# A change to a kernel

A Trainium2 kernel in Tile. Each change is traced through the code before it is run; then its result is given, and at the end why.

## The inputs

From the reference program:

~~~python
kernel_name = 'mk_xattn_ffn_d1_seqx_r4_aff8f9'
~~~

The reference program's inputs, by name, type and shape:

~~~text
x: float32 [4, 512, 512]
ctx_1024: float32 [4, 512, 256]
fside_BxSx2_0: float32 [4, 512, 2]
L0_xattn_Wq: float32 [512, 512]
L0_xattn_Wkv: float32 [256, 1024]
L0_xattn_Wout: float32 [512, 512]
L0_xattn_bout: float32 [512]
L0_ffn_w_fc: float32 [2048, 512]
L0_ffn_w_proj: float32 [512, 2048]
~~~

## The kernel

This version passes the check below.

~~~python
import math
from contextlib import ExitStack
import concourse.bass as bass
import concourse.tile as tile
from concourse import mybir
from concourse._compat import with_exitstack
from concourse.masks import make_identity
F32 = mybir.dt.float32
F32R = mybir.dt.float32r
AF = mybir.ActivationFunctionType
ALU = mybir.AluOpType
AX = mybir.AxisListType
P = 128
HD = 16
HP = 32
KS = 4 * HD
HG = 4
EPS_LN = 1e-5
EPS = 1e-6
Q_B = 128.0
ROPE_BASE = 10000.0
TWO_PI_HI = 6.28125
TWO_PI_LO = 2.0 * math.pi - 6.28125
ROUND = 1.5 * 2.0**23
SIN_MAX = 3.1415925
@with_exitstack
def xattn_ffn(
    ctx: ExitStack,
    tc: tile.TileContext,
    x: bass.AP,
    ctxT: bass.AP,
    pos: bass.AP,
    wq: bass.AP,
    wkv: bass.AP,
    wout: bass.AP,
    bout: bass.AP,
    wfcT: bass.AP,
    wprojT: bass.AP,
    out: bass.AP,
):
    nc = tc.nc
    B, S, D = x.shape
    C = ctxT.shape[1]
    F = wfcT.shape[1]
    NT = S // P
    NTT = B * NT
    KD, KC, KF = D // P, C // P, F // P
    NH = D // HD
    NG = NH // HG
    NS = 4
    NU = NT * HG // 2
    LEAD = 12
    FIRST = 10
    NES = 4
    VS = HD + 1
    FB = F // 512
    XH = 3
    RATE, RATE_END = 1.3, 1.1
    UB = 5
    PSUM = bass.MemoryType.PSUM
    const = ctx.enter_context(tc.tile_pool(name="const", bufs=1))
    big = ctx.enter_context(tc.tile_pool(name="big", bufs=1))
    small = ctx.enter_context(tc.tile_pool(name="small", bufs=4))
    dram = ctx.enter_context(tc.tile_pool(name="dram", bufs=1, space=bass.MemoryType.DRAM))
    x_sb = big.tile([P, NTT, D], F32, name="x_sb")
    wq_sb = big.tile([P, KD, D], F32, name="wq_sb", tag="w0")
    wkv_sb = big.tile([P, KC, 2 * D], F32, name="wkv_sb", tag="w1")
    wout_sb = big.tile([P, KD, D], F32, name="wout_sb")
    bout_sb = const.tile([P, D], F32, name="bout_sb")
    wfc_d = dram.tile([D, F], F32, name="wfc_d")
    wproj_d = dram.tile([F, D], F32, name="wproj_d")
    q_st, k_st = {}, {}
    q_d = [dram.tile([4 * D, S], F32, name=f"q_d{b}") for b in range(B)]
    k_d = [dram.tile([4 * D, S], F32, name=f"k_d{b}") for b in range(B)]
    av_d = [dram.tile([NG * P, S], F32, name=f"av_d{b}") for b in range(B)]
    rden_d = [dram.tile([NH, S], F32, name=f"rden_d{b}") for b in range(B)]
    trig_d = dram.tile([2, 2, HD // 2, B * S], F32, name="trig_d")
    attn = ExitStack()
    apool = attn.enter_context(tc.tile_pool(name="apool", bufs=2))
    ps_s = attn.enter_context(tc.tile_pool(name="ps_s", bufs=3, space=PSUM))
    ps_v = attn.enter_context(tc.tile_pool(name="ps_v", bufs=1, space=PSUM))
    ps_t = attn.enter_context(tc.tile_pool(name="ps_t", bufs=1, space=PSUM))
    ordered = {
        mybir.EngineType.PE,
        mybir.EngineType.DVE,
        mybir.EngineType.Activation,
        mybir.EngineType.SP,
        mybir.EngineType.Pool,
    }
    order = tc.manual_schedule(engines=ordered)
    order.__enter__()
    def load_x(b, t0=0, n=NT):
        nc.sync.dma_start(
            x_sb[:, b * NT + t0 : b * NT + t0 + n, :],
            x[b, t0 * P : (t0 + n) * P, :].rearrange("(t p) d -> p t d", p=P),
        )
    ctx_tiles = {}
    def load_ctx(b):
        ctx_tiles[b] = apool.tile([P, KC, S], F32, name=f"c_sb{b}", tag="c_sb", bufs=1)
        nc.sync.dma_start(ctx_tiles[b], ctxT[b].rearrange("(k p) s -> p k s", p=P))
    def load_columns(dst, w, c0, c1):
        nc.sync.dma_start(dst[:, :, c0:c1], w[:, c0:c1].rearrange("(k p) n -> p k n", p=P))
    TW = B * S // HD * 2
    trig_sb = apool.tile([P, 4, TW], F32, name="trig_sb", tag="es", bufs=NES)
    pos_sb = trig_sb[:, 0, :]
    load_x(0, 0, 1)
    for n in range(2):
        nc.scalar.dma_start(
            pos_sb[n * P // 2 : (n + 1) * P // 2, :],
            pos.rearrange("a (c w) -> a c w", w=TW)
            .unsqueeze(0)
            .to_broadcast([4, 2, B * S // TW, TW]),
        )
    for t in range(1, NT):
        load_x(0, t, 1)
    ctx_tiles[0] = apool.tile([P, KC, S], F32, name="c_sb0", tag="c_sb", bufs=1)
    nc.scalar.dma_start(ctx_tiles[0], ctxT[0].rearrange("(k p) s -> p k s", p=P))
    load_columns(wkv_sb, wkv, 0, P)
    load_columns(wq_sb, wq, 0, P)
    ident = const.tile([P, P], F32, name="ident")
    make_identity(nc, ident)
    ones = const.tile([P, P], F32, name="ones")
    nc.gpsimd.memset(ones, 1.0)
    mhalf = const.tile([P, NT], F32, name="mhalf")
    nc.gpsimd.memset(mhalf, -0.5)
    row = apool.tile([P, P], F32, name="row", tag="avs", bufs=1)
    r4 = row.rearrange("p (n i c) -> p n i c", n=2, i=4)
    for i in range(4):
        nc.gpsimd.memset(r4[:, :, i, :], ROPE_BASE ** (-i / 4.0))
    col = const.tile([P, 2], F32, name="col")
    nc.gpsimd.memset(col[0 : P // 2, 1:2], math.pi / 2)
    nc.gpsimd.memset(col[P // 2 : P, 1:2], 0.0)
    nc.vector.tensor_tensor(row, row, ident, ALU.mult)
    nc.vector.tensor_reduce(col[:, 0:1], row, AX.X, ALU.add)
    mparts = []
    for i in range(2):
        mp = apool.tile([P, NT, P], F32, name=f"mparts{i}", tag=f"mparts{i}", bufs=1)
        nc.gpsimd.memset(mp, 0.0)
        mparts.append(mp)
    sel_col = const.tile([P, 2], F32, name="sel_col")
    sel = const.tile([P, 2, P], F32R, name="sel")
    def make_sel():
        nc.vector.tensor_reduce(
            sel_col,
            ident.rearrange("p (h c) -> p h c", h=2)[:, :, 0:4].rearrange(
                "p h (l r) -> p r h l", r=2
            ),
            AX.XY,
            ALU.add,
        )
        for r in range(2):
            nc.vector.tensor_scalar(sel[:, r, :], ones, sel_col[:, r : r + 1], None, ALU.mult)
    VW = NH * VS + HD
    va = []
    for i in range(2):
        va_i = big.tile([P, NT, VW], F32, name=f"va{i}", tag=f"va{i}")
        nc.gpsimd.memset(va_i, 1.0)
        va.append(va_i)
    def rstd(var, scale, eps, n, name):
        r = small.tile([P, n], F32, name=name, tag=f"rstd{n}")
        nc.gpsimd.tensor_scalar(r, var, scale, eps, ALU.mult, ALU.add)
        nc.gpsimd.tensor_tensor(r, r, mhalf[:, :n], ALU.pow)
        return r
    trig = big.tile([P, 2, 2, S], F32, name="trig", tag="w5")
    def trig_tables():
        ang, turns, sines = (trig_sb[:, n, :] for n in range(1, 4))
        e = nc.vector
        e.tensor_scalar(ang, pos_sb, col[:, 0:1], col[:, 1:2], ALU.mult, ALU.add)
        e.tensor_scalar(turns, ang, 0.5 / math.pi, ROUND, ALU.mult, ALU.add)
        e.tensor_scalar(turns, turns, ROUND, None, ALU.subtract)
        for part in (TWO_PI_HI, TWO_PI_LO):
            e.scalar_tensor_tensor(ang, turns, -part, ang, ALU.mult, ALU.add)
        e.tensor_scalar(ang, ang, SIN_MAX, -SIN_MAX, ALU.min, ALU.max)
        half = P // 2
        nc.scalar.activation(sines, ang, AF.Sin)
        nc.scalar.activation(turns[half:, :], ang[half:, :], AF.Sin, scale=-1.0)
        for n, j, src in ((0, 0, sines), (0, 1, sines), (1, 0, turns), (1, 1, sines)):
            nc.sync.dma_start(
                trig_d[n, j].rearrange("r (c w) -> (r c) w", w=TW),
                src[n * half : (n + 1) * half, :],
            )
    def load_trig(b):
        for n in range(2):
            nc.sync.dma_start(
                trig[:, b % 2, n, :],
                trig_d[n]
                .rearrange("j r t -> (j r) t")[:, b * S : (b + 1) * S]
                .unsqueeze(0)
                .to_broadcast([P // HD, HD, S]),
            )
    later = {}, {}
    def put_off(k, f, end=0):
        later[end].setdefault(k, []).append(f)
    def run(k, end=0):
        for f in later[end].pop(k, []):
            f()
    def bank(name):
        if prologue[0]:
            return ps_s.tile([P, 2, S], F32, name=name, tag="s")[:, 0, :]
        return ps_t.tile([P, S], F32, name=name, tag="t")
    prologue = [True]
    norms = {}
    def norm1(b, t):
        if t == 0:
            norms[b] = [small.tile([P, NT, 2], F32, name=f"mv1_{b}", tag="mv1")]
        mv = norms[b][0]
        st = small.tile([P, 6], F32, name=f"st1_{b}_{t}", tag="st1")
        nc.vector.bn_stats(st, x_sb[:, b * NT + t, :])
        nc.vector.bn_aggr(mv[:, t, :], st)
        if t == NT - 1:
            norms[b].append(rstd(mv[:, :, 1], 1.0, EPS_LN, NT, f"r1_{b}"))
    xh, xT = {}, {}
    def normed(b, t):
        tt = b * NT + t
        mv, r = norms[b]
        xh[b, t] = apool.tile([P, D], F32, name=f"xh{tt}", tag="xh", bufs=XH)
        nc.vector.tensor_scalar(
            xh[b, t], x_sb[:, tt, :], mv[:, t, 0:1], r[:, t : t + 1], ALU.subtract, ALU.mult
        )
    def add_bias(b, t):
        nc.gpsimd.tensor_tensor(
            x_sb[:, b * NT + t, :], x_sb[:, b * NT + t, :], bout_sb, ALU.add
        )
    def product(p, w, x, start, stop):
        for j in range(P // HP):
            nc.tensor.matmul(
                p[j * HP : (j + 1) * HP, :],
                w[:, j * HP : (j + 1) * HP],
                x,
                start=start,
                stop=stop,
            )
    class Chore:
        def __init__(self, name, steps, step, post, cost=1.0, ready=0):
            self.name, self.steps, self.step, self.post = name, steps, step, post
            self.cost, self.ready, self.done = cost, ready, 0
        def go(self):
            if self.done == 0:
                self.p = bank(self.name)
            self.step(self.p, self.done)
            self.done += 1
            return self.done == self.steps
    def tokens(b, t, ready=0):
        def step(tp, _):
            if t == 0:
                xT[b] = big.tile([P, KD, S], F32, name=f"xT{b}", tag="w4")
            for k in range(KD):
                nc.tensor.transpose(
                    tp[:, k * P : (k + 1) * P], xh[b, t][:, k * P : (k + 1) * P], ident
                )
        def post(tp, k):
            put_off(
                k + 1,
                lambda: nc.scalar.copy(
                    xT[b][:, :, t * P : (t + 1) * P], tp.rearrange("p (k n) -> p k n", k=KD)
                ),
            )
            if b > 0 and t + XH < NT:
                put_off(k + 1, lambda: normed(b, t + XH), 1)
        return Chore(f"xtp{b}_{t}", 1, step, post, 0.7, ready)
    stored = set()
    SWAP = [(p // HD) * HD + (p + HD // 2) % HD for p in range(32)]
    def heads(b, n, what):
        name = f"{what}{b}_{n}"
        steps = KD if what == "q" else KC
        def step(p, k):
            src, w = (xT[b], wq_sb) if what == "q" else (ctx_tiles[b], wkv_sb)
            product(p, w[:, k, n * P : (n + 1) * P], src[:, k, :], k == 0, k == steps - 1)
        def post(p, k):
            e = nc.vector if prologue[0] else nc.gpsimd
            rot = apool.tile([P, S], F32, name=f"rot_{name}", tag="rot")
            oth = apool.tile([P, S], F32, name=f"oth_{name}", tag="oth")
            high = apool.tile([P, S], F32R, name=f"sh_{name}", tag="sh")
            low = apool.tile([P, S], F32, name=f"sl_{name}", tag="sl")
            dst = (q_d if what == "q" else k_d)[b][n * 4 * P : (n + 1) * 4 * P, :]
            rows = dst.rearrange("(p k) s -> k p s", k=4)
            def swap():
                nc.vector.stream_shuffle(oth, rot, SWAP)
                e.tensor_tensor(oth, oth, trig[:, b % 2, 1, :], ALU.mult)
                e.tensor_tensor(rot, rot, trig[:, b % 2, 0, :], ALU.mult)
                e.tensor_tensor(rot, rot, oth, ALU.add)
                if not prologue[0]:
                    e.tensor_copy(high, rot)
                    e.tensor_tensor(low, rot, high.bitcast(F32), ALU.subtract)
            def split():
                nc.scalar.copy(high, rot)
                e.tensor_tensor(low, rot, high.bitcast(F32), ALU.subtract)
            def store(part, blocks):
                for i in blocks:
                    nc.sync.dma_start(rows[i], part)
                if part is not high_f:
                    stored.add((b, n, what))
            high_f = high.bitcast(F32)
            hs, ls = ((0, 2), (1, 3)) if what == "q" else ((0, 1), (2, 3))
            put_off(k + 1, lambda: nc.scalar.copy(rot, p))
            put_off(k + 1, swap, 1)
            if prologue[0]:
                put_off(k + 1, split, 1)
            d = 1 if prologue[0] else 4
            put_off(k + d, lambda: store(high_f, hs), 1)
            put_off(k + d + (not prologue[0]), lambda: store(low, ls), 1)
        return Chore(f"{what}p{name}", steps, step, post)
    def values(b, t):
        def step(p, k):
            product(
                p,
                ctx_tiles[b][:, k, t * P : (t + 1) * P],
                wkv_sb[:, k, D : 2 * D],
                k == 0,
                k == KC - 1,
            )
        def post(p, k):
            put_off(
                k + 1,
                lambda: nc.scalar.copy(
                    va[b % 2][:, t, 0 : NH * VS].rearrange("p (h d) -> p h d", d=VS)[:, :, 0:HD],
                    p.rearrange("p (h d) -> p h d", d=HD),
                ),
            )
        return Chore(f"vp{b}_{t}", KC, step, post)
    def load_stacks(i):
        b, g = divmod(i, NG)
        r0 = g * HG * KS
        for n, st, d in (("k", k_st, k_d), ("q", q_st, q_d)):
            st[i] = big.tile([P, 2, S], F32R, name=f"{n}_st{i}", tag=f"{n}_st{i % NS}")
            nc.sync.dma_start(
                st[i].bitcast(F32),
                d[b][r0 : r0 + HG * KS, :].rearrange("(r p) s -> p r s", p=P),
            )
    half_rows = [slice(h * KS, (h + 1) * KS) for h in range(2)]
    mx = {}
    mrows = {}
    def logits(i, u):
        t, r = divmod(u, 2)
        lp = ps_s.tile([P, 2, S], F32, name=f"lp{i}_{u}", tag="s")
        for h, rows in enumerate(half_rows):
            nc.tensor.matmul(
                lp[:, h, :],
                q_st[i][rows, r, t * P : (t + 1) * P],
                k_st[i][rows, r, :],
                start=True,
                stop=True,
            )
        return lp
    def maxima(i, u, lp):
        t, r = divmod(u, 2)
        if u == 0:
            mx[i] = small.tile([P, NT, 2, 2], F32, name=f"mx{i}", tag="mx")
        nc.vector.tensor_reduce(mx[i][:, t, :, r], lp, AX.X, ALU.max, negate=True)
        if u == NU - 1:
            mp = mparts[i % 2].rearrange("p t (h c) -> p t h c", h=2)
            high = mp[:, :, :, 0:2]
            nc.vector.tensor_copy(high.bitcast(F32R), mx[i])
            nc.vector.tensor_tensor(
                mp[:, :, :, 2:4].bitcast(F32R), mx[i], high, ALU.subtract
            )
    def place_maxima(i):
        def step(tp, _):
            for t in range(NT):
                nc.tensor.transpose(tp[:, t * P : (t + 1) * P], mparts[i % 2][:, t, :], ident)
        def post(tp, k):
            mrows[i] = apool.tile([P, S], F32R, name=f"mrows{i}", tag="mrows")
            put_off(k + 1, lambda: nc.scalar.copy(mrows[i], tp))
        return Chore(f"mtp{i}", 1, step, post, 0.7)
    def exponentials(i, u):
        c, r = divmod(u, 2)
        sp = ps_s.tile([P, 2, S], F32, name=f"sp{i}_{u}", tag="s")
        for h, rows in enumerate(half_rows):
            nc.tensor.matmul(
                sp[:, h, :],
                k_st[i][rows, r, c * P : (c + 1) * P],
                q_st[i][rows, r, :],
                start=True,
                stop=False,
            )
        for h, rows in enumerate(half_rows):
            nc.tensor.matmul(
                sp[:, h, :], sel[rows, r, :], mrows[i][rows, :], start=False, stop=True
            )
        es = apool.tile([P, 2, S], F32, name=f"es{i}_{u}", tag="es", bufs=NES)
        nc.scalar.activation(es, sp, AF.Exp, scale=1.0 / math.sqrt(HD))
        return es
    def weigh(i, c, es, av):
        b, g = divmod(i, NG)
        for r in range(2):
            for h in range(2):
                j = 2 * r + h
                v0 = (g * HG + j) * VS
                nc.tensor.matmul(
                    av[j * HP : (j + 1) * HP, :],
                    va[b % 2][:, c, v0 : v0 + HP],
                    es[r][:, h, :],
                    start=c == 0,
                    stop=c == NT - 1,
                )
    aT = {}
    def attended(i, av, k):
        b, g = divmod(i, NG)
        n = g // 2
        avs = apool.tile([P, S], F32, name=f"avs{i}", tag="avs", bufs=1)
        nc.scalar.copy(avs, av)
        nc.sync.dma_start(av_d[b][g * P : (g + 1) * P, :], avs)
        if g == 0:
            aT[b] = big.tile([P, KD, S], F32, name=f"aT{b}", tag="aT", bufs=2)
        if g % 2 == 0:
            return
        rows = av_d[b][n * 2 * P : (n + 1) * 2 * P, :].rearrange("(h r) s -> h r s", r=HP)
        W = 2 * HG * S // P
        den = small.tile([P, W], F32, name=f"den{i}", tag="den", bufs=2)
        rec = rden_d[b][n * 2 * HG : (n + 1) * 2 * HG, :]
        def fetch():
            nc.sync.dma_start(den, rows[:, HD, :].rearrange("h (q w) -> h q w", w=W))
            nc.sync.dma_start(aT[b][:, n, :], rows[:, 0:HD, :])
        def invert():
            nc.vector.reciprocal(den, den)
            nc.sync.dma_start(rec.rearrange("h (q w) -> (h q) w", w=W), den)
        def spread():
            rb = big.tile([P, S], F32, name=f"rb{i}", tag="rb")
            nc.sync.dma_start(rb, rec.unsqueeze(1).to_broadcast([2 * HG, HD, S]))
            nc.gpsimd.tensor_tensor(aT[b][:, n, :], aT[b][:, n, :], rb, ALU.mult)
        put_off(k + 2, fetch, 1)
        put_off(k + 6, invert, 1)
        put_off(k + 7, spread, 1)
    def projected(b, t, ready=0):
        def step(p, k):
            product(
                p,
                aT[b][:, k, t * P : (t + 1) * P],
                wout_sb[:, k, :],
                k == 0,
                k == KD - 1,
            )
        tt = b * NT + t
        def post(p, k):
            put_off(
                k + 1, lambda: nc.vector.tensor_tensor(x_sb[:, tt, :], p, x_sb[:, tt, :], ALU.add)
            )
        return Chore(f"op{b}_{t}", KD, step, post, 1.0, ready)
    NW = F // P
    wsums = const.tile([P, 2 * NW], F32, name="wsums")
    gam_fc = const.tile([P, 3], F32, name="gam_fc")
    gam_pr = const.tile([P, 3], F32, name="gam_pr")
    def chunk(c):
        if c < NW:
            k, n = divmod(c, FB)
            rows, cols = slice(k * P, (k + 1) * P), slice(n * 512, (n + 1) * 512)
            return wfcT[rows, cols], wfc_d[rows, cols], gam_fc
        rows = slice((c - NW) * P, (c - NW + 1) * P)
        return wprojT[rows, :], wproj_d[rows, :], gam_pr
    def sum_chunk(c, k):
        w = apool.tile([P, D], F32, name=f"wm{c}", tag="wch", bufs=4)
        nc.sync.dma_start(w, chunk(c)[0])
        put_off(
            k + 4,
            lambda: nc.vector.tensor_reduce(
                wsums[:, c : c + 1], w, AX.X, ALU.add, apply_absolute_value=True
            ),
            1,
        )
    def sign_chunk(c, k):
        w = apool.tile([P, D], F32, name=f"ws{c}", tag="wch", bufs=4)
        src, dst, gam = chunk(c)
        nc.sync.dma_start(w, src)
        low = apool.tile([P, D], F32, name=f"low{c}", tag="low", bufs=1)
        def signs():
            nc.vector.scalar_tensor_tensor(w, w, gam[:, 1:2], low, ALU.is_gt, ALU.subtract)
        put_off(k + 2, lambda: nc.gpsimd.tensor_scalar(low, w, gam[:, 2:3], None, ALU.is_lt), 1)
        put_off(k + 5, signs, 1)
        put_off(k + 6, lambda: nc.sync.dma_start(dst, w), 1)
    def mean_abs(layer, gam):
        total = small.tile([P, 1], F32, name=f"total{layer}", tag="total")
        nc.vector.tensor_reduce(
            total, wsums[:, layer * NW : (layer + 1) * NW], AX.X, ALU.add
        )
        def step(gp, _):
            nc.tensor.matmul(gp[:, 0:1], ones, total, start=True, stop=True)
        def post(gp, k):
            def f():
                nc.vector.tensor_scalar(gam[:, 0:1], gp[:, 0:1], 1.0 / (F * D), None, ALU.mult)
                nc.vector.tensor_scalar(gam[:, 1:2], gam[:, 0:1], EPS, 0.5, ALU.add, ALU.mult)
                nc.vector.tensor_scalar(gam[:, 2:3], gam[:, 1:2], -1.0, None, ALU.mult)
            put_off(k + 1, f)
        return Chore(f"gp{layer}", 1, step, post, 0.3)
    wproj_sb = {}
    def load_second(i):
        for n in "kq":
            f = len(wproj_sb)
            w = big.tile([P, 2, D], F32R, name=f"wproj{f}", tag=f"{n}_st{i % NS}")
            nc.sync.dma_start(
                w.bitcast(F32),
                wproj_d[f * P : (f + 2) * P, :].rearrange("(k p) n -> p k n", p=P),
            )
            for k in range(2):
                wproj_sb[f + k] = w[:, k, :]
    mv1, f1, dT = {}, {}, {}
    def stats(i):
        st = small.tile([P, 6], F32, name=f"st2_{i}", tag="st2")
        mv1[i] = small.tile([P, 2], F32, name=f"mv2_{i}", tag="mv2")
        nc.vector.bn_stats(st, x_sb[:, i, :])
        nc.vector.bn_aggr(mv1[i], st)
        f1[i] = rstd(mv1[i][:, 1:2], 1.0 + EPS, EPS * EPS_LN, 1, f"r_a{i}")
    def prepare(i, pool, tag, bufs=2):
        d = pool.tile([P, D], F32, name=f"d{i}", tag=tag, bufs=bufs)
        nc.vector.tensor_scalar(
            d, x_sb[:, i, :], mv1[i][:, 0:1], f1[i], ALU.subtract, ALU.mult
        )
        return d
    def first_T(i, d, tp):
        b, t = divmod(i, NT)
        if t == 0:
            dT[b] = (
                big.tile([P, KD, S], F32R, name=f"dTh{b}", tag="aT", bufs=2),
                big.tile([P, KD, S], F32R, name=f"dTl{b}", tag=f"va{b % 2}"),
            )
        for k in range(KD):
            nc.tensor.transpose(tp[:, k, :], d[:, k * P : (k + 1) * P], ident)
        def split():
            high, low = (x[:, :, t * P : (t + 1) * P] for x in dT[b])
            nc.scalar.copy(high, tp)
            nc.vector.tensor_tensor(low, tp, high.bitcast(F32), ALU.subtract)
        return split
    def first_chore(t, ready):
        split = []
        def step(p, _):
            split.append(first_T(t, first_d.pop(t), p.rearrange("p (k n) -> p k n", k=KD)))
        return Chore(f"tp_d{t}", 1, step, lambda p, k: put_off(k + 1, split[0]), 0.7, ready)
    n_groups = B * NG
    n_units = n_groups * NU
    k0 = -1000
    def chore(c):
        nonlocal k0
        while not c.go():
            pass
        c.post(c.p, k0)
        k0 += 1
        run(k0)
        run(k0, 1)
    trig_tables()
    for t in range(NT):
        norm1(0, t)
    load_trig(0)
    load_columns(wkv_sb, wkv, D, 2 * D)
    load_columns(wkv_sb, wkv, P, D)
    load_columns(wq_sb, wq, P, D)
    for t in range(XH):
        normed(0, t)
    prologue[0] = False
    first_keys = heads(0, 0, "k")
    while not first_keys.go():
        pass
    prologue[0] = True
    for t in range(NT):
        chore(tokens(0, t))
        if t + XH < NT:
            normed(0, t + XH)
    first_keys.post(first_keys.p, k0)
    chore(heads(0, 0, "q"))
    load_stacks(0)
    load_stacks(1)
    for what in "kq":
        chore(heads(0, 1, what))
    make_sel()
    load_x(1)
    nc.sync.dma_start(bout_sb, bout.to_broadcast([P, D]))
    prologue[0] = False
    lps = {}
    fill = [values(0, t) for t in range(NT)]
    for n in range(FIRST + 1):
        k0 += 1
        run(k0)
        if n < FIRST:
            lps[n] = logits(*divmod(n, NU))
        if n > 0:
            maxima(*divmod(n - 1, NU), lps.pop(n - 1))
        run(k0, 1)
        if fill:
            if fill[0].go():
                fill[0].post(fill[0].p, k0)
                fill.pop(0)
        if n == NU + 1:
            c = place_maxima(0)
            c.go()
            c.post(c.p, k0)
    assert not fill
    nc.sync.dma_start(wout_sb, wout.rearrange("(k p) n -> p k n", p=P))
    k0 += 1
    for d in later:
        for k in sorted(d):
            d.setdefault(max(k - k0, 0), []).extend(d.pop(k))
    stream = []
    done = FIRST
    for s in range(n_units):
        stream.append(("s", s))
        lead = LEAD + 1 if s < n_units - 3 * NU else LEAD + 3
        for _ in range(2):
            if done < min(s + lead, n_units):
                stream.append(("l", done))
                done += 1
    bursts = [stream[j : j + 3] for j in range(0, len(stream), 3)]
    burst_of = {x: k for k, burst in enumerate(bursts) for x in burst}
    def when(i, u=0):
        return burst_of["s", i * NU + u]
    def prepared(b, ready):
        yield [tokens(b, t, ready) for t in range(NT)] + [
            heads(b, n, w) for n in range(2) for w in "kq"
        ] + [values(b, t) for t in range(NT)]
        yield [heads(b, 2, w) for w in "kq"]
        yield [heads(b, 3, w) for w in "kq"]
    def projections(b):
        return [projected(b, t, when((b + 1) * NG + 2, 4)) for t in range(NT)]
    queue = [heads(0, n, w) for n in (2, 3) for w in "kq"]
    queue += sum(prepared(1, when(2)), [])
    a, c2, c3 = prepared(2, when(NG))
    op = projections(0)
    queue += a + op[:2] + c2 + op[2:] + c3
    a, c2, c3 = prepared(3, when(2 * NG))
    queue += a + projections(1) + c2 + c3
    n_prep = len(queue)
    queue += projections(2)
    queue += [first_chore(t, when(n_groups - 2, 2 * t + 1) + 1) for t in range(NT)]
    n_queue = len(queue)
    loads_behind = {
        f"kpk{b}_3": lambda b=b: (load_ctx(b + 1), load_trig(b + 1)) for b in range(B - 1)
    }
    wanted = []
    urgent = []
    due = []
    av, es, first_d = {}, {}, {}
    open_chore = None
    credit = 0.0
    for k, burst in enumerate(bursts):
        run(k)
        for kind, s in burst:
            i, u = divmod(s, NU)
            if kind == "l":
                lp = logits(i, u)
                maxima(i, u, lp)
                if u == NU - 1:
                    urgent.append((k + 1, place_maxima(i)))
                continue
            b, g = divmod(i, NG)
            if i == 0 and u in (2, 5):
                wanted.append(2 + u // 4)
            if u == 6 and 4 <= i + 3 < n_groups:
                wanted.append(i + 3)
            while wanted and {(wanted[0] // NG, wanted[0] % NG // 2, w) for w in "kq"} <= stored:
                load_stacks(wanted.pop(0))
            if i in (0, 4) and u == 0:
                load_x(2 + i // 4)
            if u % 2 == 0 and (b == 0 and g == 0 or b < 2 and g == 5):
                norm1(b + 1 + (g > 0), u // 2)
            if u % 2 == 0 and u // 2 < XH and (b == 0 and g == 1 or b < 2 and g == 7):
                normed(b + 1 + (g > 1), u // 2)
            if g == 5 and u % 2 == 0:
                add_bias(b, u // 2)
            if u in (2, 6):
                c = 2 * i + u // 4
                if c < 2 * NW:
                    sum_chunk(c, k)
                c -= 18
                if 0 <= c < 2 * NW:
                    sign_chunk(c, k)
            if u == 6 and i in (8, 16):
                urgent.append((k, mean_abs(i // 8 - 1, (gam_fc, gam_pr)[i // 8 - 1])))
            if b == B - 1:
                if g >= NG - NS and u == NU - 1:
                    load_second(i)
                if g == 4 and u == 0:
                    wfc_sb = []
                    for n, tag in enumerate(("w0", "w1", "w4", "w5")):
                        wfc_sb.append(big.tile([P, F], F32R, name=f"wfc{n}", tag=tag))
                        nc.sync.dma_start(wfc_sb[n].bitcast(F32), wfc_d[n * P : (n + 1) * P, :])
                if g == 5 and u < NT:
                    stats(u)
                if g == 6 and u % 2 == 0:
                    first_d[u // 2] = prepare(u // 2, apool, "xh", XH)
            es[u] = exponentials(i, u)
            if u % 2:
                due.append((k + 1, i, u // 2, (es[u - 1], es[u])))
        run(k, 1)
        while due and due[0][0] <= k:
            _, j, c, e = due.pop(0)
            if c == 0:
                av[j] = ps_v.tile([P, S], F32, name=f"av{j}", tag="v")
            weigh(j, c, e, av[j])
            if c == NT - 1:
                put_off(k + 1, lambda j=j, k=k: attended(j, av.pop(j), k + 1))
        credit = min(credit + (RATE if n_queue - len(queue) < n_prep else RATE_END), 3.0)
        used_bank = False
        next_urgent = urgent[0][0] if urgent else 10**6
        g_next = min(
            (burst_of["l", j * NU + NU - 1] + 1
             for j in range(n_groups)
             if ("l", j * NU + NU - 1) in burst_of and burst_of["l", j * NU + NU - 1] + 1 >= k),
            default=10**6,
        )
        next_urgent = min(next_urgent, g_next)
        while True:
            if open_chore is None:
                if urgent and urgent[0][0] <= k:
                    if used_bank:
                        break
                    open_chore = urgent.pop(0)[1]
                    open_chore.urgent = True
                elif queue and queue[0].ready <= k and not used_bank and credit >= queue[0].cost:
                    c = queue[0]
                    if next_urgent <= k or c.steps > 2.2 * (next_urgent - k):
                        break
                    open_chore = queue.pop(0)
                    open_chore.urgent = False
                else:
                    break
            left = open_chore.steps - open_chore.done
            must = open_chore.urgent or next_urgent - k <= 1
            if not must and credit < open_chore.cost:
                break
            credit -= open_chore.cost
            if open_chore.go():
                if open_chore.name in loads_behind:
                    put_off(k + 1, loads_behind[open_chore.name], 1)
                open_chore.post(open_chore.p, k)
                open_chore = None
                used_bank = True
    assert not queue and not urgent and open_chore is None, (len(queue), len(urgent))
    for _, j, c, e in due:
        weigh(j, c, e, av[j])
    left = sorted(later[0].keys() | later[1].keys())
    attended(n_groups - 1, av.pop(n_groups - 1), left[-1])
    for k in left:
        run(k)
        run(k, 1)
    nc.scalar.activation(small.tile([P, 1], F32, name="gelu_1", tag="gelu_1"), ones[:, 0:1], AF.Gelu)
    left = sorted(later[1])
    run(left[0], 1)
    order.__exit__(None, None, None)
    attn.close()
    fpool = ctx.enter_context(tc.tile_pool(name="fpool", bufs=2))
    ps_h = ctx.enter_context(tc.tile_pool(name="ps_h", bufs=2, space=PSUM))
    ps_o = ctx.enter_context(tc.tile_pool(name="ps_o", bufs=1, space=PSUM))
    ps_x = ctx.enter_context(tc.tile_pool(name="ps_x", bufs=1, space=PSUM))
    ps_m = ctx.enter_context(tc.tile_pool(name="ps_m", bufs=1, space=PSUM))
    ones_r = fpool.tile([P, P], F32R, name="ones_r", bufs=1)
    wsum = fpool.tile([P, D], F32, name="wsum", bufs=1)
    hid, parts, acc, fin, outs, opre = {}, {}, {}, {}, {}, {}
    def xbank(name):
        return ps_x.tile([P, KD, P], F32, name=name, tag="x")
    def first(b, f):
        hp = ps_h.tile([P, S], F32, name=f"hp{b}_{f}", tag="h")
        for k in range(KD):
            for half in range(2):
                nc.tensor.matmul(
                    hp,
                    wfc_sb[k][:, f * P : (f + 1) * P],
                    dT[b][half][:, k, :],
                    start=half == 0 and k == 0,
                    stop=half == 1 and k == KD - 1,
                )
        hid[b, f] = fpool.tile([P, S], F32, name=f"h{b}_{f}", tag="h", bufs=3)
        nc.scalar.activation(hid[b, f], hp, AF.Gelu, scale=gam_fc[:, 0:1])
    def split(b, f):
        x = hid.pop((b, f))
        high = fpool.tile([P, S], F32R, name=f"hh{b}_{f}", tag="hh", bufs=UB)
        nc.scalar.copy(high, x)
        low = fpool.tile([P, S], F32R, name=f"hl{b}_{f}", tag="hl", bufs=UB)
        if f == 0:
            acc[b] = [
                fpool.tile([P, S], F32, name=f"acc{n}{b}", tag=f"acc{n}") for n in range(2)
            ]
            nc.scalar.activation(acc[b][1], x, AF.Square)
            nc.vector.tensor_tensor(low, x, high.bitcast(F32), ALU.subtract)
            acc[b].append(x)
        else:
            sq = fpool.tile([P, S], F32, name=f"sq{b}_{f}", tag="sq")
            nc.scalar.activation(sq, x, AF.Square)
            old = acc[b].pop() if f == 1 else acc[b][0]
            nc.vector.tensor_tensor(acc[b][0], old, x, ALU.add)
            nc.vector.tensor_tensor(low, x, high.bitcast(F32), ALU.subtract)
            nc.vector.tensor_tensor(acc[b][1], acc[b][1], sq, ALU.add)
        parts[b, f] = (high, low)
    def second(b, f, t):
        if f == 0 and t == 0:
            outs[b] = [
                ps_o.tile([P, D], F32, name=f"fp{b}_{i}", tag=f"o{i}") for i in range(NT)
            ]
        for half in range(2):
            nc.tensor.matmul(
                outs[b][t],
                parts[b, f][half][:, t * P : (t + 1) * P],
                wproj_sb[f],
                start=half == 0 and f == 0,
                stop=half == 1 and f == KF - 1,
            )
    def column_sums():
        p = ps_m.tile([P, D], F32, name="wsp", tag="m")
        for f in range(KF):
            nc.tensor.matmul(p, ones_r, wproj_sb[f], start=f == 0, stop=f == KF - 1)
        nc.scalar.copy(wsum, p)
    def totals(b):
        p = ps_m.tile([P, 2, NT], F32, name=f"tot{b}", tag="m")
        for n in range(2):
            for t in range(NT):
                nc.tensor.matmul(
                    p[:, n, t : t + 1],
                    acc[b][n][:, t * P : (t + 1) * P],
                    ones[:, 0:1],
                    start=True,
                    stop=True,
                )
        m = small.tile([P, 3, NT], F32, name=f"m{b}", tag="m")
        nc.vector.tensor_scalar(m[:, 0, :], p[:, 0, :], -1.0 / F, None, ALU.mult)
        nc.vector.tensor_scalar(m[:, 1, :], p[:, 1, :], 1.0 / F, None, ALU.mult)
        nc.gpsimd.tensor_tensor(m[:, 2, :], m[:, 0, :], m[:, 0, :], ALU.mult)
        nc.gpsimd.tensor_tensor(m[:, 1, :], m[:, 1, :], m[:, 2, :], ALU.subtract)
        nc.gpsimd.tensor_scalar(m[:, 1, :], m[:, 1, :], 0.0, None, ALU.max)
        r = rstd(m[:, 1, :], 1.0, EPS, NT, f"r_b{b}")
        nc.gpsimd.tensor_tensor(r, r, gam4, ALU.mult)
        fin[b] = (m, r)
    def centered(b, t):
        o = fpool.tile([P, D], F32, name=f"o{b}_{t}", tag="o", bufs=4)
        nc.vector.scalar_tensor_tensor(
            o, wsum, fin[b][0][:, 0, t : t + 1], outs[b][t], ALU.mult, ALU.add
        )
        opre[b, t] = o
    def finish(b, t):
        o = opre.pop((b, t))
        nc.vector.scalar_tensor_tensor(
            o, o, fin[b][1][:, t : t + 1], x_sb[:, b * NT + t, :], ALU.mult, ALU.add
        )
        nc.sync.dma_start(out[b, t * P : (t + 1) * P, :], o)
    ordered = {mybir.EngineType.PE, mybir.EngineType.DVE, mybir.EngineType.Activation}
    with tc.manual_schedule(engines=ordered):
        gam4 = small.tile([P, NT], F32, name="gam4", tag="gam4")
        nc.gpsimd.tensor_scalar(gam4, ones[:, 0:NT], gam_pr[:, 0:1], None, ALU.mult)
        steps = [(b, f) for b in range(B) for f in range(KF)]
        todo = list(steps)
        after = {}
        ds = {}
        hold = 0
        def behind(n, f):
            after.setdefault(n, []).append(f)
        for n, s in enumerate(left[1:]):
            behind(2 + n, lambda s=s: run(s, 1))
        for n in range(len(steps) + 4):
            on = n < len(steps)
            if on:
                b, f = steps[n]
                first(b, f)
                split(b, f)
                if f == KF - 1 and b + 1 < B:
                    behind(n + 1, lambda b=b: totals(b))
            if on and b == 0 and 6 <= f < 6 + NT:
                t = f - 6
                p = xbank(f"op{B - 1}_{t}").rearrange("p k n -> p (k n)")
                for k in range(KD):
                    nc.tensor.matmul(
                        p,
                        aT[B - 1][:, k, t * P : (t + 1) * P],
                        wout_sb[:, k, :],
                        start=k == 0,
                        stop=k == KD - 1,
                    )
                i = (B - 1) * NT + t
                nc.vector.tensor_tensor(x_sb[:, i, :], p, x_sb[:, i, :], ALU.add)
            if on and b + 1 < B:
                at = (10, 11, 13, 14) if b == 0 else (6, 9, 12, 14)
                for t in range(NT):
                    i = (b + 1) * NT + t
                    if f == at[t] - 4:
                        stats(i)
                    elif f == at[t] - 2:
                        ds[i] = prepare(i, fpool, "d")
                    elif f == at[t]:
                        first_T(i, ds.pop(i), xbank(f"tp_d{i}"))()
            if n == 3:
                nc.vector.tensor_copy(ones_r, ones)
            if n == 7:
                column_sums()
            count = 0
            while todo and count < 2 and n >= hold:
                sb, sf = todo[0]
                m = sb * KF + sf
                if on and n - m < 2:
                    break
                if sb == B - 1 and sf >= KF - 2:
                    break
                todo.pop(0)
                count += 1
                for t in range(NT):
                    second(sb, sf, t)
                if sf == KF - 1:
                    hold = n + 3
                    for t in range(NT):
                        behind(n, lambda b=sb, t=t: centered(b, t))
                        behind(n + 1 + t, lambda b=sb, t=t: finish(b, t))
                    break
            for x in after.pop(n, []):
                x()
            if not on and len(todo) == 2:
                break
        for n in sorted(after):
            for x in after[n]:
                x()
        for t in range(NT):
            for sb, sf in todo:
                second(sb, sf, t)
            if t == 0:
                totals(B - 1)
            centered(B - 1, t)
            if t > 0:
                finish(B - 1, t - 1)
        finish(B - 1, NT - 1)
def kernel(
    x,
    ctx_1024,
    fside_BxSx2_0,
    L0_xattn_Wq,
    L0_xattn_Wkv,
    L0_xattn_Wout,
    L0_xattn_bout,
    L0_ffn_w_fc,
    L0_ffn_w_proj,
):
    import numpy as np
    import concourse.bacc as bacc
    from concourse.bass_utils import run_bass_kernel_spmd
    D = np.shape(x)[-1]
    def by_pair(w):
        w = np.asarray(w)
        w = w.reshape(w.shape[0], D // HD, 2, 4, 2).transpose(0, 1, 4, 3, 2)
        return w.reshape(w.shape[0], D)
    wkv = np.asarray(L0_xattn_Wkv)
    arrays = {
        "x": np.asarray(x),
        "ctxT": np.asarray(ctx_1024).transpose(0, 2, 1),
        "pos": np.asarray(fside_BxSx2_0).reshape(-1, 2).T,
        "wq": by_pair(L0_xattn_Wq),
        "wkv": np.concatenate([by_pair(wkv[:, :D]), wkv[:, D:]], axis=1),
        "wout": np.asarray(L0_xattn_Wout),
        "bout": np.asarray(L0_xattn_bout).reshape(1, D),
        "wfcT": np.asarray(L0_ffn_w_fc).T,
        "wprojT": np.asarray(L0_ffn_w_proj).T,
    }
    arrays = {f"in_{k}": np.ascontiguousarray(a) for k, a in arrays.items()}
    nc = bacc.Bacc("TRN2", target_bir_lowering=False, num_devices=1)
    args = [
        nc.dram_tensor(k, a.shape, mybir.dt.from_np(a.dtype), kind="ExternalInput").ap()
        for k, a in arrays.items()
    ]
    args.append(nc.dram_tensor("out", np.shape(x), F32, kind="ExternalOutput").ap())
    with tile.TileContext(nc) as tc:
        xattn_ffn(tc, *args)
    r = run_bass_kernel_spmd(nc, [arrays], core_ids=[0])
    return r.results[0]["out"]
~~~

## The check

Each version is built for the chip and then run in the instruction-level simulator with its race detector on. The run must end, and the outputs must be finite and agree with the reference within bounds. A version can fail by a data race, a semaphore race, a deadlock, NaN or inf, wrong values, a read of memory that it has not written, or a refusal by the build. The simulator fills memory that was never written with NaN and refuses most reads of bytes that still belong to an earlier tile. Tile gives a tile its slot at its first write; tiles of one tag take their slots in the order in which the code first writes them, while other ready work may be reordered; a deadlock over slots is found when the kernel is built. The race detector takes semaphore waits and drains, with what follows from them, as order. Queue order serves between TensorE's matmuls and transposes, except in the row-tile case below; on another engine it does not order a compute instruction's write after an earlier compute instruction's read, whatever the distance. It also counts as data races, when nothing orders them, two engines on one PSUM bank and 32-partition quadrant, reads included; two matmuls from different row tiles of one tiling mode into one bank and quadrant; and two Pool instructions in which different Q7 cores both read or both write the same 16 partitions, the cores being counted from each operand's start partition. A wait on an engine's compute instruction covers its earlier compute instructions. Most reads of SBUF or PSUM bytes last written under another tensor's name are refused, padding included.

## Change 1, to the kernel above

~~~diff
--- before.py
+++ after.py
@@ -49,7 +49,7 @@
     NG = NH // HG
     NS = 4
     NU = NT * HG // 2
-    LEAD = 12
+    LEAD = 14
     FIRST = 10
     NES = 4
     VS = HD + 1
@@ -240,24 +240,23 @@
             self.step(self.p, self.done)
             self.done += 1
             return self.done == self.steps
-    def tokens(b, t, ready=0):
-        def step(tp, _):
-            if t == 0:
-                xT[b] = big.tile([P, KD, S], F32, name=f"xT{b}", tag="w4")
-            for k in range(KD):
+    half_rows = [slice(h * KS, (h + 1) * KS) for h in range(2)]
+    def transposed(name, tiles):
+        tp = ps_s.tile([P, 2, S], F32, name=name, tag="s")
+        for n, x in enumerate(tiles):
+            for h, rows in enumerate(half_rows):
                 nc.tensor.transpose(
-                    tp[:, k * P : (k + 1) * P], xh[b, t][:, k * P : (k + 1) * P], ident
+                    tp[:, h, n * KS : (n + 1) * KS], x[rows, :], ident[rows, rows]
                 )
-        def post(tp, k):
-            put_off(
-                k + 1,
-                lambda: nc.scalar.copy(
-                    xT[b][:, :, t * P : (t + 1) * P], tp.rearrange("p (k n) -> p k n", k=KD)
-                ),
-            )
-            if b > 0 and t + XH < NT:
-                put_off(k + 1, lambda: normed(b, t + XH), 1)
-        return Chore(f"xtp{b}_{t}", 1, step, post, 0.7, ready)
+        return tp[:, :, 0 : len(tiles) * KS].rearrange("p h (n j) -> p h n j", j=KS)
+    def by_half(x):
+        return x.rearrange("p n (h j) -> p h n j", h=2)
+    def tokens(b, t):
+        if t == 0:
+            xT[b] = big.tile([P, KD, S], F32, name=f"xT{b}", tag="w4")
+        x = xh[b, t]
+        tp = transposed(f"xtp{b}_{t}", [x[:, k * P : (k + 1) * P] for k in range(KD)])
+        nc.scalar.copy(by_half(xT[b][:, :, t * P : (t + 1) * P]), tp)
     stored = set()
     SWAP = [(p // HD) * HD + (p + HD // 2) % HD for p in range(32)]
     def heads(b, n, what):
@@ -327,7 +326,6 @@
                 st[i].bitcast(F32),
                 d[b][r0 : r0 + HG * KS, :].rearrange("(r p) s -> p r s", p=P),
             )
-    half_rows = [slice(h * KS, (h + 1) * KS) for h in range(2)]
     mx = {}
     mrows = {}
     def logits(i, u):
@@ -355,13 +353,9 @@
                 mp[:, :, :, 2:4].bitcast(F32R), mx[i], high, ALU.subtract
             )
     def place_maxima(i):
-        def step(tp, _):
-            for t in range(NT):
-                nc.tensor.transpose(tp[:, t * P : (t + 1) * P], mparts[i % 2][:, t, :], ident)
-        def post(tp, k):
-            mrows[i] = apool.tile([P, S], F32R, name=f"mrows{i}", tag="mrows")
-            put_off(k + 1, lambda: nc.scalar.copy(mrows[i], tp))
-        return Chore(f"mtp{i}", 1, step, post, 0.7)
+        mrows[i] = apool.tile([P, S], F32R, name=f"mrows{i}", tag="mrows")
+        tp = transposed(f"mtp{i}", [mparts[i % 2][:, t, :] for t in range(NT)])
+        nc.scalar.copy(by_half(mrows[i].rearrange("p (t n) -> p t n", t=NT)), tp)
     def exponentials(i, u):
         c, r = divmod(u, 2)
         sp = ps_s.tile([P, 2, S], F32, name=f"sp{i}_{u}", tag="s")
@@ -512,18 +506,16 @@
                 big.tile([P, KD, S], F32R, name=f"dTh{b}", tag="aT", bufs=2),
                 big.tile([P, KD, S], F32R, name=f"dTl{b}", tag=f"va{b % 2}"),
             )
-        for k in range(KD):
-            nc.tensor.transpose(tp[:, k, :], d[:, k * P : (k + 1) * P], ident)
-        def split():
-            high, low = (x[:, :, t * P : (t + 1) * P] for x in dT[b])
-            nc.scalar.copy(high, tp)
-            nc.vector.tensor_tensor(low, tp, high.bitcast(F32), ALU.subtract)
-        return split
-    def first_chore(t, ready):
-        split = []
-        def step(p, _):
-            split.append(first_T(t, first_d.pop(t), p.rearrange("p (k n) -> p k n", k=KD)))
-        return Chore(f"tp_d{t}", 1, step, lambda p, k: put_off(k + 1, split[0]), 0.7, ready)
+        high, low = (x[:, :, t * P : (t + 1) * P] for x in dT[b])
+        tiles = [d[:, k * P : (k + 1) * P] for k in range(KD)]
+        if tp is None:
+            tp = transposed(f"tp_d{i}", tiles)
+            high, low = by_half(high), by_half(low)
+        else:
+            for k in range(KD):
+                nc.tensor.transpose(tp[:, k, :], tiles[k], ident)
+        nc.scalar.copy(high, tp)
+        nc.vector.tensor_tensor(low, tp, high.bitcast(F32), ALU.subtract)
     n_groups = B * NG
     n_units = n_groups * NU
     k0 = -1000
@@ -550,7 +542,7 @@
         pass
     prologue[0] = True
     for t in range(NT):
-        chore(tokens(0, t))
+        tokens(0, t)
         if t + XH < NT:
             normed(0, t + XH)
     first_keys.post(first_keys.p, k0)
@@ -578,9 +570,7 @@
                 fill[0].post(fill[0].p, k0)
                 fill.pop(0)
         if n == NU + 1:
-            c = place_maxima(0)
-            c.go()
-            c.post(c.p, k0)
+            place_maxima(0)
     assert not fill
     nc.sync.dma_start(wout_sb, wout.rearrange("(k p) n -> p k n", p=P))
     k0 += 1
@@ -600,10 +590,12 @@
     burst_of = {x: k for k, burst in enumerate(bursts) for x in burst}
     def when(i, u=0):
         return burst_of["s", i * NU + u]
+    first_queries = {}
     def prepared(b, ready):
-        yield [tokens(b, t, ready) for t in range(NT)] + [
-            heads(b, n, w) for n in range(2) for w in "kq"
-        ] + [values(b, t) for t in range(NT)]
+        qs = [heads(b, 0, "k")] + [values(b, t) for t in range(3)] + [heads(b, 0, "q")]
+        qs[0].ready = ready
+        first_queries[b] = qs[-1]
+        yield qs + [values(b, 3), heads(b, 1, "k"), heads(b, 1, "q")]
         yield [heads(b, 2, w) for w in "kq"]
         yield [heads(b, 3, w) for w in "kq"]
     def projections(b):
@@ -617,31 +609,37 @@
     queue += a + projections(1) + c2 + c3
     n_prep = len(queue)
     queue += projections(2)
-    queue += [first_chore(t, when(n_groups - 2, 2 * t + 1) + 1) for t in range(NT)]
     n_queue = len(queue)
     loads_behind = {
         f"kpk{b}_3": lambda b=b: (load_ctx(b + 1), load_trig(b + 1)) for b in range(B - 1)
     }
     wanted = []
+    next_tokens = {f"qpq{b}_3": b + 1 for b in range(B - 1)}
     urgent = []
     due = []
-    av, es, first_d = {}, {}, {}
+    av, es = {}, {}
     open_chore = None
     credit = 0.0
+    heads_of = {}
     for k, burst in enumerate(bursts):
         run(k)
+        todo = heads_of.pop(k, [])
+        if todo:
+            todo.pop(0)()
+            if todo:
+                heads_of[k + 1] = todo + heads_of.get(k + 1, [])
         for kind, s in burst:
             i, u = divmod(s, NU)
             if kind == "l":
                 lp = logits(i, u)
                 maxima(i, u, lp)
                 if u == NU - 1:
-                    urgent.append((k + 1, place_maxima(i)))
+                    heads_of.setdefault(k + 2, []).insert(0, lambda i=i: place_maxima(i))
                 continue
             b, g = divmod(i, NG)
             if i == 0 and u in (2, 5):
                 wanted.append(2 + u // 4)
-            if u == 6 and 4 <= i + 3 < n_groups:
+            if u == 3 and 4 <= i + 3 < n_groups:
                 wanted.append(i + 3)
             while wanted and {(wanted[0] // NG, wanted[0] % NG // 2, w) for w in "kq"} <= stored:
                 load_stacks(wanted.pop(0))
@@ -649,8 +647,6 @@
                 load_x(2 + i // 4)
             if u % 2 == 0 and (b == 0 and g == 0 or b < 2 and g == 5):
                 norm1(b + 1 + (g > 0), u // 2)
-            if u % 2 == 0 and u // 2 < XH and (b == 0 and g == 1 or b < 2 and g == 7):
-                normed(b + 1 + (g > 1), u // 2)
             if g == 5 and u % 2 == 0:
                 add_bias(b, u // 2)
             if u in (2, 6):
@@ -673,7 +669,8 @@
                 if g == 5 and u < NT:
                     stats(u)
                 if g == 6 and u % 2 == 0:
-                    first_d[u // 2] = prepare(u // 2, apool, "xh", XH)
+                    d = prepare(u // 2, apool, "xh", XH)
+                    heads_of.setdefault(k + 2, []).append(lambda t=u // 2, d=d: first_T(t, d, None))
             es[u] = exponentials(i, u)
             if u % 2:
                 due.append((k + 1, i, u // 2, (es[u - 1], es[u])))
@@ -688,13 +685,6 @@
         credit = min(credit + (RATE if n_queue - len(queue) < n_prep else RATE_END), 3.0)
         used_bank = False
         next_urgent = urgent[0][0] if urgent else 10**6
-        g_next = min(
-            (burst_of["l", j * NU + NU - 1] + 1
-             for j in range(n_groups)
-             if ("l", j * NU + NU - 1) in burst_of and burst_of["l", j * NU + NU - 1] + 1 >= k),
-            default=10**6,
-        )
-        next_urgent = min(next_urgent, g_next)
         while True:
             if open_chore is None:
                 if urgent and urgent[0][0] <= k:
@@ -719,6 +709,12 @@
                 if open_chore.name in loads_behind:
                     put_off(k + 1, loads_behind[open_chore.name], 1)
                 open_chore.post(open_chore.p, k)
+                if open_chore.name in next_tokens:
+                    n = next_tokens[open_chore.name]
+                    first_queries[n].ready = k + 9
+                    for t in range(NT):
+                        put_off(k + 1 + t, lambda n=n, t=t: normed(n, t), 1)
+                        heads_of.setdefault(k + 4 + t, []).append(lambda n=n, t=t: tokens(n, t))
                 open_chore = None
                 used_bank = True
     assert not queue and not urgent and open_chore is None, (len(queue), len(urgent))
@@ -870,7 +866,7 @@
                     elif f == at[t] - 2:
                         ds[i] = prepare(i, fpool, "d")
                     elif f == at[t]:
-                        first_T(i, ds.pop(i), xbank(f"tp_d{i}"))()
+                        first_T(i, ds.pop(i), xbank(f"tp_d{i}"))
             if n == 3:
                 nc.vector.tensor_copy(ones_r, ones)
             if n == 7:
~~~

### Trace

1. Hunks in order.
   - `LEAD` goes from 12 to 14.
   - `half_rows` moves up. New `transposed` takes a `ps_s` tile (tag "s", 3 slots of two banks). New `by_half` permutes a view.
   - `tokens` and `place_maxima` become direct calls, no longer chores on `ps_t`.
   - `first_T` takes `tp=None`, and `first_chore` goes.
   - The prologue calls `tokens` and `place_maxima` directly.
   - `prepared` is reordered, with `first_queries`.
   - `heads_of` runs at most one transpose call per burst.
   - `load_stacks(i+3)` moves from u=6 to u=3.
   - `normed` moves behind `next_tokens`; the `g_next` limit goes.

2. Sizes. `x` is [4, 512, 512], so S=512, NT=4 and NU=8. With D=512, NH=32, NG=8, B=4, there are 256 units. `assert not fill` over 11 trips with four `values` needs KC of at most 2.

3. Do the two row tiles of `transposed` share a bank? `tp[:, h, n*KS:(n+1)*KS]`: h=0 reads partitions 0-63 and writes bank 0 of the tile; h=1 reads 64-127 and writes bank 1. S=512 fp32 is 2 KiB, one whole bank. The Trainium skill's PSUM page forbids different row tiles in one bank and quadrant at once; here each bank sees one row tile. A slot's previous user has been read by ACT or DVE before the slot is handed on, so that change of user is waited for.

4. Shapes and values. Input [64,128] with identity [64,64] (start 0 or 64) gives [128,64]. So `tp[p,h,n,j]` = x_n[64h+j, p]. `by_half` maps column 64h+j of block n to [h,n,j], the same element. For `mrows`, t, h and j cover all 512 columns, so the `sel` matmuls read only written bytes. Only columns 0:256 of each bank are read, and exactly those are written.

5. Operand ranks. `low`, `high` and the `xT` view have three free dims (steps 64, 512, 1) beside the partition; `tp` merges to two. That is within a three-dimensional pattern. In `first_T`, DVE takes one PSUM input and one SBUF input. ACT and DVE both read `tp`, but DVE also reads `high`, which ACT writes, so a wait separates the reads.

6. Stream with LEAD 14. `done` goes 10, 12, 14, 16, 18, 19 and then equals s+15. From s=232 the lead is 17: 248, 250, and 256 after s=239. Total entries are 256+246=502, so bursts 0 to 167.

7. Is `mrows[i]` in place before `exponentials(i,0)`? The last logits of group i are issued at s=8i-7, and placement is two bursts later. The use at s=8i is about 4.7 bursts later. Group 1: l15 in burst 2, placed in 4, used by s8 (entry 20) in burst 6. Group 31: l255 is entry 485, burst 161, placed in 163; s248 is in 164. Met each time. The `mrows` tag has two slots, and group i+2 is placed after s=8i+9, when group i is finished.

8. Do all `first_T` calls run before the bursts end? s240-242 are burst 162, s243-245 are 163, s246-248 are 164. The calls land at 164 (t=0 and t=1), 165 and 166. One per burst gives t=0 at 164, t=1 at 165, t=2 at 166, t=3 at 167. Burst 167 is the last, holding s255, so nothing is lost. The `d3` tile, fourth on three "xh" slots, is prepared in 164 after t=0's transposes.

9. Does `dTh0` take `aT[2]`'s slot while `projections(2)` still read it? They are ready from s212 (entry 428, burst 142): 16 steps at 1.1 per burst with up to 3 saved, ending near 155, before 164. `dTl0` takes `va0`, last read for b=2.

10. Chores, first trips. `kpk0_2` ends in burst 1, `qpq0_2` in 4, `kpk0_3` in 6, `qpq0_3` in 9. The n=2 low store runs in burst 9, so stacks 4 load in burst 10; l32 follows s18 in burst 13. In general stacks i+3 load at s=8i+3, and their logits start at s=8i+10. The reused slot is group i-1's, whose last exponentials precede.

11. Are tokens ready before the first query head? With k=9: `normed(1,t)` in 10-13, tokens in 13-16, `first_queries[1].ready`=18. A placement in the window delays tokens by one; placements lie five or more bursts apart, so the last is at most k+8, one below k+9. `qpq{b}_3` matches `f"{what}p{name}"`, and the query head follows it in the queue, so `ready` is set in time.

12. Are norms complete? `norms[1]` ends in burst 5, before 10. `norms[2]` ends at s46, burst 32; `qpq1_3` ends near burst 35. `norms[3]` ends at s110, burst 74; 48 steps from burst 44 cannot end before about 79. `add_bias` touches those rows later still. `xT[b+1]`, one slot, is written only after `qpq{b}_3` read its predecessor.

13. Can `normed(n,3)` deadlock? It runs in burst k+4, after tokens 0 at that burst's start. If a placement delays tokens 0 to k+5, DVE waits for a transpose later in the code. What PE needs before that transpose, such as maxima, copies and exponentials, stands ahead of `normed` in the code. PE arrives and frees the slot, so there is no cycle.

14. Slots in the dense tail. In burst 164, `sp248` takes the slot of t=0's transpose, freed by an ACT copy and a DVE subtract queued ahead of `es246`. `es246` needs the weigh of 242 and 243, which PE reaches after `sp248`. No cycle.

15. `va0` for b=2: `values(2,0)` follows `kpk2_0`, ready at s64's burst; its copy comes at least two bursts later, after group 7's last weigh. The new order keeps old readers first.

16. Forecast: a pass. The riskiest new access is the two-row-tile transpose, closed by `tp[:, h, ...]` giving each half its own bank. The tightest schedule is `first_T(3)` in burst 167, which still runs. The remaining doubt is in the hand-run credit counts.

Verdict before the run: it passes the check (chance of passing: 86 in 100).

### Result

The version passed the check.

## Why change 1 passed

A near version deadlocked:

~~~text
DeadlockException: Deadlock detected!
Tile xT1_731 (needed by I-741, InstTensorCopy from kernel.py::259) is waiting for a slot of tag 'w4' of pool 'big' (bufs=1); all of that tag's slots are held by xT0_196.
Tile mtp2_777 (needed by I-778, InstMatmult from kernel.py::248) is waiting for a slot of tag 's' of pool 'ps_s' (bufs=3); all of that tag's slots are held by sp1_2_746, sp1_3_758, xtp1_0_732.
If the tiles on a line above must be live at the same time, raise bufs= for their tag or give some of them another tag.
  line 941, in kernel: with tile.TileContext(nc) as tc:
~~~

From that version to this one:

~~~diff
--- before.py
+++ after.py
@@ -591,8 +591,10 @@
     def when(i, u=0):
         return burst_of["s", i * NU + u]
+    first_queries = {}
     def prepared(b, ready):
-        qs = [heads(b, n, w) for n in range(2) for w in "kq"] + [values(b, t) for t in range(NT)]
+        qs = [heads(b, 0, "k")] + [values(b, t) for t in range(3)] + [heads(b, 0, "q")]
         qs[0].ready = ready
-        yield qs
+        first_queries[b] = qs[-1]
+        yield qs + [values(b, 3), heads(b, 1, "k"), heads(b, 1, "q")]
         yield [heads(b, 2, w) for w in "kq"]
         yield [heads(b, 3, w) for w in "kq"]
@@ -600,9 +602,9 @@
         return [projected(b, t, when((b + 1) * NG + 2, 4)) for t in range(NT)]
     queue = [heads(0, n, w) for n in (2, 3) for w in "kq"]
-    queue += sum(prepared(1, when(2, 6)), [])
-    a, c2, c3 = prepared(2, when(NG + 1))
+    queue += sum(prepared(1, when(2)), [])
+    a, c2, c3 = prepared(2, when(NG))
     op = projections(0)
     queue += a + op[:2] + c2 + op[2:] + c3
-    a, c2, c3 = prepared(3, when(2 * NG + 1))
+    a, c2, c3 = prepared(3, when(2 * NG))
     queue += a + projections(1) + c2 + c3
     n_prep = len(queue)
@@ -613,4 +615,5 @@
     }
     wanted = []
+    next_tokens = {f"qpq{b}_3": b + 1 for b in range(B - 1)}
     urgent = []
     due = []
@@ -645,8 +648,4 @@
             if u % 2 == 0 and (b == 0 and g == 0 or b < 2 and g == 5):
                 norm1(b + 1 + (g > 0), u // 2)
-            if u % 2 == 0 and (b == 0 and g == 1 or b < 2 and g == 7):
-                n, t = b + 1 + (g > 1), u // 2
-                normed(n, t)
-                heads_of.setdefault(k + 2, []).append(lambda n=n, t=t: tokens(n, t))
             if g == 5 and u % 2 == 0:
                 add_bias(b, u // 2)
@@ -711,4 +710,10 @@
                     put_off(k + 1, loads_behind[open_chore.name], 1)
                 open_chore.post(open_chore.p, k)
+                if open_chore.name in next_tokens:
+                    n = next_tokens[open_chore.name]
+                    first_queries[n].ready = k + 9
+                    for t in range(NT):
+                        put_off(k + 1 + t, lambda n=n, t=t: normed(n, t), 1)
+                        heads_of.setdefault(k + 4 + t, []).append(lambda n=n, t=t: tokens(n, t))
                 open_chore = None
                 used_bank = True
~~~

The riskiest place was tag "w4": `xT[b]` has one slot there. `tokens(n, 0)` makes the new `xT`, and its ACT copy cannot start until the last query chore of the previous batch, `qpq{b}_3`, has read the old one.

The near version called `tokens(n, t)` at a fixed position, for `tokens(1, 0)` `k + 2` after u=0 of group 1. By the burst list that is burst 8, while by the printed credit rule, with KC=2, `qpq0_3` takes its last step at the end of burst 9. PE must first issue `mtp2`, at the start of burst 9.

The message fits. The `xT1` copy waits for `xT0`. `xtp1_0` waits for that copy, and `sp1_2` and `sp1_3` likely wait for exponentials queued behind it on ACT. So `mtp2` finds no "s" slot, and PE never reaches the last `qpq0_3` matmuls.

The passing version schedules tokens inside `if open_chore.name in next_tokens:`, reached only after `open_chore.go()` returned true for `qpq{b}_3`. The readers then precede the transposes of `tokens(n, 0)` in PE order, so they do not wait behind its copy. In the kernel before the change, tokens were chores queued behind that same head. The rule, one slot released only after its last reader, comes from the code and the message.

The trace in hindsight. Step 12 decided it: "`xT[b+1]`, one slot, is written only after `qpq{b}_3` read its predecessor", which is exactly what the near version lacked. Recounting step 10's credits at 1.3 gives chores ending in bursts 1, 4, 6 and 9, as stated, with KC=2. The 502 entries, bursts 0 to 167, and `first_T(3)` in 167 also recount. The pass settles the doubt about the credit counts only as far as the build and simulator go; a chip run is not run. Step 13 asked about deadlock on "xh" slots, while the near version's fault lay in "w4".

To carry over. When work leaves a queue for a fixed place in the instruction order, check for each single-slot tag it first writes that the last reader of the old tile is issued earlier, or that no engine queued behind the blocked write holds up that reader.
